# Four-layer cross-attention and recurrent mixing block over a batch of sixteen

A Trainium2 kernel in raw Bass, and a series of changes to it. Each change is traced through the code, then its result is given.

The kernel takes sixteen batch rows through three attention layers and one recurrent layer, two rows a turn, in a loop of eight turns that each engine runs on its own. The sync engine loads inputs and stores `OUT`; TensorE fills a ring of three PSUM banks plus separate PSUM buffers for scores, transposes and sums; ACT and DVE empty them; gpsimd builds the masked keys, the norm factors and the seeds of the scan. Order between engines comes from semaphores that are never reset: `done` adds to them, and `need` waits for `i * PER_TURN[name]` plus a count within the turn. Several buffers reused across turns are guarded by `need_last_turn`, and the names in `AHEAD` start one ahead through a preload on gpsimd.

## The inputs

The reference program's inputs, by name, type and shape:

~~~text
x: float32 [16, 128, 256]
ctx_2048: float32 [16, 128, 256]
mask_BxS2_ik0: int32 [16, 128]
mask_Bx1xSxS2_ff0: float32 [16, 1, 128, 128]
mask_BxS2_bf1: bool [16, 128]
L0_xattn_q_w: float32 [256, 256]
L0_xattn_q_b: float32 [256]
L0_xattn_kv_w: float32 [256, 512]
L0_xattn_kv_b: float32 [512]
L0_xattn_out_w: float32 [256, 256]
L0_xattn_out_b: float32 [256]
L0_xattn_postnorm_w: float32 [256]
L0_xattn_mlp_w1: float32 [256, 1024]
L0_xattn_mlp_b1: float32 [1024]
L0_xattn_mlp_w2: float32 [1024, 256]
L0_xattn_mlp_b2: float32 [256]
L1_xattn_Wq: float32 [256, 256]
L1_xattn_bq: float32 [256]
L1_xattn_Wk: float32 [256, 64]
L1_xattn_bk: float32 [64]
L1_xattn_Wv: float32 [256, 64]
L1_xattn_bv: float32 [64]
L1_xattn_Wo: float32 [256, 256]
L1_xattn_bo: float32 [256]
L1_xattn_gamma: float32 [256]
L1_xattn_beta: float32 [256]
L2_xattn_ln1_w: float32 [256]
L2_xattn_ln1_b: float32 [256]
L2_xattn_ln2_w: float32 [256]
L2_xattn_ln2_b: float32 [256]
L2_xattn_maa_x: float32 [256]
L2_xattn_maa_w: float32 [256]
L2_xattn_maa_k: float32 [256]
L2_xattn_maa_v: float32 [256]
L2_xattn_maa_r: float32 [256]
L2_xattn_maa_g: float32 [256]
L2_xattn_maa_w1: float32 [256, 160]
L2_xattn_maa_w2: float32 [5, 32, 256]
L2_xattn_time_decay: float32 [256]
L2_xattn_decay_w1: float32 [256, 64]
L2_xattn_decay_w2: float32 [64, 256]
L2_xattn_faaaa: float32 [32, 8, 1]
L2_xattn_Wr: float32 [256, 256]
L2_xattn_Wk: float32 [256, 256]
L2_xattn_Wv: float32 [256, 256]
L2_xattn_Wg: float32 [256, 256]
L2_xattn_Wo: float32 [256, 256]
L2_xattn_gn_w: float32 [256]
L2_xattn_gn_b: float32 [256]
L2_xattn_fmaa_k: float32 [256]
L2_xattn_fmaa_r: float32 [256]
L2_xattn_fWk: float32 [256, 256]
L2_xattn_fWr: float32 [256, 256]
L2_xattn_fWv: float32 [256, 256]
L3_xattn_Wq: float32 [256, 256]
L3_xattn_Wk: float32 [256, 256]
L3_xattn_Wv: float32 [256, 256]
L3_xattn_Wo: float32 [256, 256]
L3_xattn_ln_gamma: float32 [256]
L3_xattn_ln_beta: float32 [256]
L3_xattn_gate: float32 [1]
~~~

## The kernel

This version passes the check below. Parts that the changes do not touch are left out, as marked.

~~~python
from contextlib import ExitStack
import concourse.bass as bass
from concourse import mybir
F32 = mybir.dt.float32
I32 = mybir.dt.int32
U8 = mybir.dt.uint8
ALU = mybir.AluOpType
ACT = mybir.ActivationFunctionType
AX = mybir.AxisListType
P = 128
BATCH = 16
PAIR = 2
TURNS = BATCH // PAIR
C = 256
CT = C // P
T = PAIR * P
MLP = 4 * C
MT = MLP // P
LORA = 32
DECAY = 64
BIG = 1e30
HUGE = 3e38
# ... lines 23 to 27 left out
COLS = ["q0_b", "k0_b", "b1_0", "b1_1", "b1_2", "b1_3", "post_w", "q1_b", "k1_b", "ln1_w", "ln1_b", "maa_x",
        "maa_w", "maa_k", "maa_v", "maa_r", "maa_g", "decay", "bonus", "gn_w", "gn_b", "ln2_w", "ln2_b",
        "fmaa_k", "fmaa_r", "ln3_w", "ln3_b"]
ROWS = ["v0_b", "o0_b", "b2", "o1_b", "gamma", "beta", "v1_b"]
JOBS = [("xT", "A"), ("cT", "D"), ("q0", "D"), ("k0c", "A"), ("k0l", "A"), ("v0c", "D"), ("v0l", "D"),
# ... lines 33 to 36 left out
        ("mw", "D"), ("mk", "D"), ("mv", "D"), ("mr", "D"), ("mg", "D"), ("d1", "A"), ("d2", "A"),
        ("k2", "A"), ("v2", "D"), ("r2", "A"), ("g2", "A"), ("bonus", "D")] + \
       [(f"vr{n}", "D") for n in range(8)] + \
       [("yT", "A"), ("ynT", "A"), ("o2", "D"), ("xcT", "A"), ("fr", "A"), ("fk", "A"), ("fv", "D"),
        ("x4T", "A"), ("q3", "A"), ("sum3", "A"), ("o3", "D")]
BANKS = 3
NAMES = [n for n, _ in JOBS]
EVACS = {e: [n for n, by in JOBS if by == e] for e in "AD"}
NJ = {0: 16, 1: 16, 3: 8}
FIRST = {0: 0, 1: 16, 3: 32}
NJOBS = sum(NJ.values())
def attention_jobs(layer):
    if layer == 0:
        return [(ct, bb, j) for ct in range(CT) for bb in range(PAIR) for j in range(0, 8, 2)]
    if layer == 3:
        return [(ct, bb, j) for bb in range(PAIR) for ct in range(CT) for j in (0, 4)]
    return [(gp, bb, half * 8 + ct * 4) for bb in range(PAIR) for ct in range(CT)
            for gp in range(2) for half in range(2)]
PER_TURN = dict(
    x_in=16, c_in=16, m0_in=16, m1_in=16, m3_in=16, s0_in=32,
    product=len(JOBS), emptied_A=len(EVACS["A"]), emptied_D=len(EVACS["D"]),
    scores=NJOBS, masked=NJOBS, exps=NJOBS, turned=NJOBS, turned_D=NJOBS // 2, turned_A=NJOBS // 2,
    pv=NJOBS, summed=3, attn=3, mask_bias=3, keys0=16, keys1=16, keys3=16,
    stats3=1, stats1=1, stats2=1, stats4=1, rstd3=1, rstd0=1, rstd1=1, rstd2=1, rstd4=1, rstd_g=1,
    cn=1, xo=1, xb2=1, ssq=1, hn=1, xb1=1, n1=1, x2=1, n2=1,
    xxx=1, xf=5, w=1, ruk=1, seed=8, scan=8, z=8,
    gathered=8, y=1, yc=1, sq=1, gvar=1, yn=1, y2=1, n4=1, xk2=1, xr2=1, kk=1, x4=1, out_done=16,
    dve=0, pool=0, state_cols=1)
PER_TURN.update(dve=12, pool=7)
AHEAD = {"attn", "cn", "emptied_A", "emptied_D", "exps", "keys3", "mask_bias", "masked", "out_done", "pv",
         "seed", "turned", "turned_A", "turned_D", "xb2"}
def build(nc, x, ctx, m0, m1, m3, wl0, wl1, wl2, wl3, cols, rows, gate, out):
    x = x.rearrange("(n b) t c -> n t b c", b=PAIR)
    out = out.rearrange("(n b) t c -> n t b c", b=PAIR)
    ctx_in = ctx.rearrange("(n b) t c -> n t b c", b=PAIR)
    state_in = ctx.rearrange("(n b) t c -> n b (t c)", b=PAIR)[:, :, 2 * C:10 * C]\
        .rearrange("n b (k p j) -> n b p k j", k=CT, j=8)
    m0 = m0.rearrange("(n b) s -> n b s", b=PAIR)
    m3 = m3.rearrange("(n b) s -> n b s", b=PAIR)
    m1 = m1.rearrange("(n b) l s -> n l b s", b=PAIR)
    with ExitStack() as st:
        def sb(name, shape, dt=F32):
            return st.enter_context(nc.sbuf_tensor(name, [P] + shape, dt))
        def sem(name):
            return st.enter_context(nc.semaphore(name))
        def weights(prefix, table, total):
            tile = sb(prefix, [total])
            at, views = 0, {}
            for n, (kt, width) in table.items():
                views[n] = tile[:, at:at + kt * width].rearrange("p (k n) -> p k n", k=kt)
                at += kt * width
            assert at == total
            return tile, views
        def width(table):
            return sum(a * b for a, b in table.values())
# ... lines 92 to 96 left out
        rowt = sb("rowt", [len(ROWS), C])
        col = {n: [colt[:, k, ct:ct + 1] for ct in range(CT)] for k, n in enumerate(COLS)}
        row = {n: rowt[:, k, :] for k, n in enumerate(ROWS)}
        gate_t = sb("gate_t", [2])
# ... lines 101 to 107 left out
        minus_half = sb("minus_half", [64])
        slot = [sb(f"slot{n}", [512]) for n in range(1, 23)]
        def tm(n):
            return slot[n - 1][:, :].rearrange("p (b c) -> p b c", b=PAIR)
        def cm(n):
            return slot[n - 1][:, :].rearrange("p (k t) -> p k t", k=CT)
        X, CX = tm(1), tm(2)
        xT, cT, aT, CN = cm(3), cm(4), cm(5), tm(6)
        Q = cm(7)
        XO, XB2, H, HN, nT, X1, XB1 = tm(8), tm(9), tm(10), tm(11), cm(12), tm(13), tm(14)
        x1T, attnT, sumT, Y1, X2 = cm(3), cm(15), cm(16), tm(8), tm(9)
        sx, xxx, tT = cm(18), cm(12), cm(19)
        tmp = [cm(20), cm(21)]
        xf = [cm(3), cm(4), cm(5), cm(6), cm(10)]
        dT, w0 = cm(13), cm(12)
        rT, kT, vT, gT = cm(7), cm(14), cm(15), cm(16)
        ruk, Dv, y, yt, yc, sq, yn = cm(3), cm(4), cm(5), tm(6), tm(10), tm(20), tm(21)
        y2a, y2, X3, sxc, xk2, xr2 = cm(12), cm(13), tm(8), cm(18), cm(19), cm(20)
        rr, kk0, kk, tmpv, X4, x4T, OUT = tm(21), cm(10), cm(6), tm(5), tm(9), cm(3), tm(22)
        B16 = tm(20)
        EW = tm(11)
        shifted = sb("shifted", [CT, PAIR, P + 1])
        wP = sb("wP", [CT, PAIR, P + 1])
        state_cols = sb("state_cols", [CT, PAIR, 2])
        k0T = sb("k0T", [CT, PAIR, 2 * P])
# ... lines 133 to 144 left out
        mb3 = sb("mb3", [PAIR, P])
        s0 = sb("s0", [PAIR, CT, 8])
        S = sb("S", [2, 512])
        E = sb("E", [2, 512])
        ET = sb("ET", [4, 4, P])
        nmax = sb("nmax", [4, 4])
        esum = {l: sb(f"esum{l}", [PAIR, 32]) for l in (0, 1, 3)}
        einv = {l: sb(f"einv{l}", [PAIR, 32]) for l in (0, 1, 3)}
        n_scan = 4 * PAIR * (P + 1)
        kv = keysA[:, 0:n_scan].rearrange("p (u a b t) -> p u a b t", u=2, a=2, b=PAIR)
        SS = keysA[:, n_scan:2 * n_scan].rearrange("p (u a b t) -> p u a b t", u=2, a=2, b=PAIR)
        Z = keysA[:, 2 * n_scan:2 * n_scan + 4 * T].rearrange("p (u a t) -> p u a t", u=2, a=2)
        bst = sb("bst", [PAIR, 6])
        mv = {n: sb(f"mv{n}", [PAIR, 2]) for n in (3, 1, 2, 4)}
        rs = {n: sb(f"rs{n}", [PAIR]) for n in (0, 3, 1, 2, 4)}
        veps = sb("veps", [64])
        ssq = sb("ssq", [PAIR])
        gsum = sb("gsum", [64])
        gvar = sb("gvar", [64])
        grs = sb("grs", [64])
        junk = tm(21)
        ring = [st.enter_context(nc.psum_tensor(f"ring{n}", [P, 512], F32)) for n in range(BANKS)]
        psS = [st.enter_context(nc.psum_tensor(f"psS{n}", [P, 512], F32)) for n in range(2)]
        psT = [st.enter_context(nc.psum_tensor(f"psT{n}", [P, 4, P], F32)) for n in range(2)]
        psO = st.enter_context(nc.psum_tensor("psO", [P, CT, T], F32))
        sems = {n: sem("s_" + n) for n in PER_TURN}
        s_w = sem("weights_in")
        s_const = sem("s_const")
        s_setup = sem("s_setup")
        s_setup_d = sem("s_setup_d")
        waited_in, i_reg = {}, {}
        seen = {n: 0 for n in PER_TURN}
        def done(ins, name, by=1):
            ins.then_inc(sems[name], by)
            seen[name] += by
            return seen[name]
        def need(eng, i, name, k=None):
            eng.wait_ge(sems[name], i * PER_TURN[name] + (PER_TURN[name] if k is None else k) + (name in AHEAD))
        def need_plain(eng, i, *signals):
            held = waited_in[eng]
            for (n, k), reg in zip(signals, held):
                eng.reg_mul(reg, i_reg[eng], PER_TURN[n])
                eng.reg_add(reg, reg, (PER_TURN[n] if k is None else k) + (n in AHEAD))
            counts = [(sems[n], reg) for (n, k), reg in zip(signals, held)]
            eng.wait_ge(s_w, 7 * 16)
            for s, count in counts:
                eng.wait_ge(s, count)
        def count_of(name):
            by = dict(JOBS)[name]
            return "emptied_" + by, EVACS[by].index(name) + 1
        def need_last_turn(eng, i, name):
            assert name in AHEAD
            eng.wait_ge(sems[name], i * PER_TURN[name] + 1)
        def bank(name, three=None):
            b = ring[NAMES.index(name) % BANKS][:, :]
            return b.rearrange("p (a b) -> p a b", a=2)
        def emptied(eng, i, name):
            by = dict(JOBS)[name]
            need(eng, i, "emptied_" + by, EVACS[by].index(name) + 1)
        def produced(eng, i, name):
            need(eng, i, "product", NAMES.index(name) + 1)
        block = st.enter_context(nc.Block())
        @block.sync
        def _(sp):
            sp.dma_start(W0t[:, :], wl0).then_inc(s_w, 16)
            sp.dma_start(colt[:, :, :], cols).then_inc(s_w, 16)
            sp.dma_start(rowt[:, :, :], rows.partition_broadcast(P)).then_inc(s_w, 16)
            sp.dma_start(gate_t[:, 0:1], gate.partition_broadcast(P)).then_inc(s_w, 16)
            sp.dma_start(W3t[:, :], wl3).then_inc(s_w, 16)
            sp.dma_start(W1t[:, :], wl1).then_inc(s_w, 16)
            sp.dma_start(W2t[:, :], wl2).then_inc(s_w, 16)
            with sp.Fori(0, TURNS) as i:
                need_last_turn(sp, i, "xb2")
                sp.dma_start(X, x[i]).then_inc(sems["x_in"], 16)
                need_last_turn(sp, i, "cn")
                sp.dma_start(CX, ctx_in[i]).then_inc(sems["c_in"], 16)
                need_last_turn(sp, i, "mask_bias")
                sp.dma_start(m0i[:, :, :], m0[i].partition_broadcast(P)).then_inc(sems["m0_in"], 16)
                sp.dma_start(m3i[:, :, :], m3[i].partition_broadcast(P)).then_inc(sems["m3_in"], 16)
                need_last_turn(sp, i, "masked")
                sp.dma_start(mb1[:, :, :], m1[i]).then_inc(sems["m1_in"], 16)
                need_last_turn(sp, i, "seed")
                for bb in range(PAIR):
                    sp.dma_start(s0[:, bb, :, :], state_in[i][bb]).then_inc(sems["s0_in"], 16)
                emptied(sp, i, "o3")
                sp.dma_start(out[i], OUT).then_inc(sems["out_done"], 16)
            sp.wait_ge(sems["out_done"], TURNS * 16 + 1)
        @block.tensor
        def _(pe):
            pe.wait_ge(s_setup_d, 4)
            pe.wait_ge(s_w, 7 * 16)
            with pe.Fori(0, TURNS) as i:
                def start(name):
                    n = NAMES.index(name)
                    if n >= BANKS:
                        emptied(pe, i, NAMES[n - BANKS])
                    else:
                        need_last_turn(pe, i, "emptied_A")
                        need_last_turn(pe, i, "emptied_D")
                    return bank(name)
                def transposes(name, src):
                    b = start(name)
                    for a in range(2):
                        for c in range(2):
                            m = pe.transpose(b[:, c, a * P:(a + 1) * P], src[:, a, c * P:(c + 1) * P], ident[:, :])
                    done(m, "product")
                def channel_major(name, w, src, tiles=2, m0=0):
                    b = start(name)
                    kt = w.shape[1]
                    for a in range(tiles):
                        for k in range(kt):
                            m = pe.matmul(b[:, a, :], w[:, k, m0 + a * P:m0 + (a + 1) * P], src[:, k, :],
                                          start=(k == 0), stop=(k == kt - 1))
                    done(m, "product")
                def token_major(name, src, w):
                    b = start(name)
                    kt, n = w.shape[1], w.shape[2]
                    for bb in range(PAIR):
                        for k in range(kt):
                            m = pe.matmul(b[:, bb, 0:n], src[:, k, bb * P:(bb + 1) * P], w[:, k, :],
                                          start=(k == 0), stop=(k == kt - 1))
                    done(m, "product")
                def attention(layer, keys, V):
                    jobs = attention_jobs(layer)
                    f = FIRST[layer]
                    def scores(n):
                        t, bb, j = jobs[n]
                        if f + n >= 2:
                            need(pe, i, "masked", f + n - 1)
                        else:
                            need_last_turn(pe, i, "masked")
                        if layer == 0:
                            need(pe, i, "keys0", t * 8 + j + 2)
                            rhs = keys[t][:, j:j + 2, bb, :]
                        else:
                            need(pe, i, f"keys{layer}", j + 4 if layer == 1 else t * 8 + j + 4)
                            rhs = keys[t][:, j:j + 4, bb * P:(bb + 1) * P]
                        done(pe.matmul(psS[(f + n) % 2][:, :], Q[:, t, bb * P:(bb + 1) * P], rhs,
                                       start=True, stop=True), "scores")
                    def turn(n):
                        g = f + n
                        need(pe, i, "exps", g + 1)
                        if g >= 2:
                            need(pe, i, "turned_D" if g % 2 == 0 else "turned_A", g // 2)
                        else:
                            need_last_turn(pe, i, "turned_D" if g % 2 == 0 else "turned_A")
                        for k in range(4):
                            m = pe.transpose(psT[g % 2][:, k, :], E[:, g % 2, k * P:(k + 1) * P], ident[:, :])
                        done(m, "turned")
# ... lines 294 to 418 left out
                def spread_v(u):
                    ct, j = u // 4, 2 * (u % 4)
                    b = start(f"vr{u}")
                    for a in range(2):
                        m = pe.matmul(b[:, a, :], spread[:, j + a, :], vT[:, ct, :], start=True, stop=True)
                    done(m, "product")
                def gather_y(u):
                    ct, j = u // 4, 2 * (u % 4)
                    need(pe, i, "z", u + 1)
                    for a in range(2):
                        m = pe.matmul(psO[:, ct, :], gather[:, j + a, :], Z[:, u % 2, a, :],
                                      start=(j + a == 0), stop=(j + a == 7), skip_group_check=True)
                    done(m, "gathered")
# ... lines 432 to 461 left out
        def _(act):
            act.wait_ge(s_w, 7 * 16)
            act.activation(gate_t[:, 1:2], gate_t[:, 0:1], ACT.Tanh).then_inc(s_setup, 1)
            with act.Fori(0, TURNS) as i:
                def copy_out(name, dst):
                    produced(act, i, name)
                    done(act.activation(dst, bank(name), ACT.Copy), "emptied_A")
                def affine(name, dsts, scale, bias, func=ACT.Identity):
                    produced(act, i, name)
                    for a, d in enumerate(dsts):
                        kw = {}
                        if bias is not None:
                            kw["bias"] = bias[a]
                        if scale is not None:
                            kw["scale"] = scale[a]
                        ins = act.activation(d, bank(name)[:, a, :] if len(d.shape) == 2 else
                                             bank(name)[:, a, :].rearrange("p (b t) -> p b t", b=PAIR), func, **kw)
                    done(ins, "emptied_A")
                def attention(layer):
                    jobs = attention_jobs(layer)
                    f = FIRST[layer]
                    def exps(n):
                        g = f + n
                        t, bb, j = jobs[n]
                        need(act, i, "masked", g + 1)
                        if g >= 2:
                            need(act, i, "turned", g - 1)
                        else:
                            need_last_turn(act, i, "turned")
                        heads = 2 if layer == 0 else 4
                        w = 512 // heads
                        for h in range(heads):
                            jj = j + h
                            if layer == 1:
                                at = (jj % 8) * 4 + 2 * t + jj // 8
                            else:
                                at = t * 8 + (jj % 4) * 2 + jj // 4
                            ins = act.activation(E[:, g % 2, h * w:(h + 1) * w], S[:, g % 2, h * w:(h + 1) * w],
                                                 ACT.Exp, bias=nmax[:, g % 4, h:h + 1], scale=-1.0,
                                                 accum_out=esum[layer][:, bb, at:at + 1])
                        done(ins, "exps")
                    def unturn(n):
                        g = f + n
                        if g % 2 == 0:
                            return
                        need(act, i, "turned", g + 1)
                        if g >= 4:
                            need(act, i, "pv", g - 3)
                        else:
                            need_last_turn(act, i, "pv")
                        done(act.activation(ET[:, g % 4, :, :], psT[g % 2][:, :, :], ACT.Copy), "turned_A")
                    for n in range(len(jobs) + 3):
                        if n < len(jobs):
                            exps(n)
                        if 0 <= n - 3 < len(jobs):
                            unturn(n - 3)
                    copy_out(f"sum{layer}", sumT)
                copy_out("xT", xT)
                affine("k0c", [k0T[:, a, :, 0:P] for a in range(CT)], None, col["k0_b"])
                affine("k0l", [k0T[:, a, :, P:2 * P] for a in range(CT)], None, col["k0_b"])
                affine("aT", [aT[:, a, :] for a in range(CT)], col["ln3_w"], col["ln3_b"])
                need_last_turn(act, i, "keys3")
                copy_out("k3", k3T[:, :, :])
                attention(0)
                emptied(act, i, "o0")
                for bb in range(PAIR):
                    ins = act.activation(junk[:, bb, :], H[:, bb, :], ACT.Square, accum_out=ssq[:, bb:bb + 1])
                done(ins, "ssq")
                need(act, i, "rstd0")
                for bb in range(PAIR):
                    ins = act.activation(HN[:, bb, :], H[:, bb, :], ACT.Copy, scale=rs[0][:, bb:bb + 1])
                done(ins, "hn")
                for u in range(4):
                    affine(f"u{u}", [hT[:, 2 * u + a, :] for a in range(2)], None, col[f"b1_{u}"],
                           ACT.Gelu_apprx_tanh)
                copy_out("x1T", x1T)
                produced(act, i, "k1")
                done(act.activation(k1T[:, :], bank("k1")[:, 0, :], ACT.Identity, bias=col["k1_b"][0]), "emptied_A")
                attention(1)
                affine("xaT", [shifted[:, a, :, 1:P + 1] for a in range(CT)], col["ln1_w"], col["ln1_b"])
                produced(act, i, "t")
                act.activation(tT[:, 0, :], bank("t")[:, 0, :], ACT.Tanh)
                done(act.activation(tT[0:LORA, 1, :], bank("t")[0:LORA, 1, :], ACT.Tanh), "emptied_A")
                produced(act, i, "d1")
                done(act.activation(dT[0:DECAY, 0, :], bank("d1")[0:DECAY, 0, :], ACT.Tanh), "emptied_A")
                affine("d2", [w0[:, a, :] for a in range(CT)], None, col["decay"], ACT.Exp)
                need(act, i, "emptied_A", EVACS["A"].index("d2") + 1)
                for a in range(CT):
                    ins = act.activation(wP[:, a, :, 1:P + 1], w0[:, a, :].rearrange("p (b t) -> p b t", b=PAIR),
                                         ACT.Exp, scale=-1.0)
                done(ins, "w")
                copy_out("k2", kT)
                copy_out("r2", rT)
                produced(act, i, "g2")
                done(act.activation(gT, bank("g2"), ACT.Silu), "emptied_A")
                copy_out("yT", yt)
                need(act, i, "yc")
                done(act.activation(sq, yc, ACT.Square), "sq")
                affine("ynT", [y2a[:, a, :] for a in range(CT)], col["gn_w"], col["gn_b"])
                affine("xcT", [shifted[:, a, :, 1:P + 1] for a in range(CT)], col["ln2_w"], col["ln2_b"])
                produced(act, i, "fr")
                done(act.activation(rr, bank("fr"), ACT.Sigmoid), "emptied_A")
                produced(act, i, "fk")
                done(act.activation(kk0, bank("fk"), ACT.Relu), "emptied_A")
                emptied(act, i, "fk")
                done(act.activation(kk, kk0, ACT.Square), "kk")
                copy_out("x4T", x4T)
                produced(act, i, "q3")
                done(act.activation(Q, bank("q3"), ACT.Copy, scale=0.25), "emptied_A")
                attention(3)
        @block.vector
        def _(dve):
# ... lines 574 to 583 left out
            for j in range(8):
                dve.tensor_scalar(spread[:, j, :].rearrange("p (a b) -> p a b", b=8),
                                  head8[:, :].unsqueeze(2).to_broadcast([P, 16, 8]), lane8[:, j:j + 1], None,
                                  ALU.mult)
            for j in range(8):
# ... lines 589 to 595 left out
            with dve.Fori(0, TURNS) as i:
                def step(ins):
                    need(dve, i, "dve", done(ins, "dve"))
                def norm_stats(src, n):
                    for bb in range(PAIR):
                        ins = dve.bn_stats(bst[:, bb, :], src[:, bb, :])
                    need_plain(dve, i, ("dve", done(ins, "dve")))
                    for bb in range(PAIR):
                        ins = dve.bn_aggr(mv[n][:, bb, :], bst[:, bb, :])
                    done(ins, f"stats{n}")
                def normalise(dst, src, n, name):
                    need(dve, i, f"stats{n}")
                    need(dve, i, f"rstd{n}")
                    for bb in range(PAIR):
                        ins = dve.tensor_scalar(dst[:, bb, :], src[:, bb, :], mv[n][:, bb, 0:1],
                                                rs[n][:, bb:bb + 1], ALU.subtract, ALU.mult)
                    done(ins, name)
                def add_out(name, dst, add, sig):
                    produced(dve, i, name)
                    done(dve.tensor_tensor(dst, bank(name), add, ALU.add), "emptied_D")
                def attention(layer, bias):
                    jobs = attention_jobs(layer)
                    f = FIRST[layer]
                    def mask(n):
                        g = f + n
                        t, bb, j = jobs[n]
                        need_plain(dve, i, ("scores", g + 1), ("exps", g - 1 if g >= 2 else 0))
                        heads = 2 if layer == 0 else 4
                        w = 512 // heads
                        for h in range(heads):
                            ins = dve.tensor_tensor_reduce(S[:, g % 2, h * w:(h + 1) * w],
                                                           psS[g % 2][:, h * w:(h + 1) * w], bias[:, bb, :],
                                                           -1.0, HUGE, ALU.add, ALU.min,
                                                           nmax[:, g % 4, h:h + 1])
                        done(ins, "masked")
                    def unturn(n):
                        g = f + n
                        if g % 2 == 1:
                            return
                        need(dve, i, "turned", g + 1)
                        if g >= 4:
                            need(dve, i, "pv", g - 3)
                        else:
                            need_last_turn(dve, i, "pv")
                        done(dve.tensor_copy(ET[:, g % 4, :, :], psT[g % 2][:, :, :]), "turned_D")
                    for n in range(len(jobs) + 3):
                        if n < len(jobs):
                            mask(n)
                        if 0 <= n - 3 < len(jobs):
                            unturn(n - 3)
                    need(dve, i, "exps", f + len(jobs))
                    heads = 16 if layer != 1 else 32
                    inv = einv[layer][:, :, 0:heads]
                    step(dve.reciprocal(inv, esum[layer][:, :, 0:heads]))
                    done(dve.tensor_copy(EW.rearrange("p b (h d) -> p b h d", h=heads),
                                         inv.unsqueeze(3).to_broadcast([P, PAIR, heads, C // heads])), "summed")
                    emptied(dve, i, f"sum{layer}")
                    need(dve, i, "pv", f + len(jobs))
                    done(dve.tensor_tensor(attnT, psO[:, :, :], sumT, ALU.mult), "attn")
# ... lines 655 to 722 left out
                def token_shift(state_col, dst):
                    step(dve.tensor_copy(shifted[:, :, :, 0:1], state_cols[:, :, :, state_col:state_col + 1]))
                    step(dve.tensor_tensor(dst.rearrange("p k (b t) -> p k b t", b=PAIR), shifted[:, :, :, 0:P],
                                           shifted[:, :, :, 1:P + 1], ALU.subtract))
                def now(a):
                    return shifted[:, a, :, 1:P + 1]
                def halves(ap):
                    return ap.rearrange("p (b t) -> p b t", b=PAIR)
# ... lines 731 to 755 left out
                for u in range(8):
                    ct = u // 4
                    produced(dve, i, f"vr{u}")
                    if u >= 2:
                        need(dve, i, "scan", u - 1)
                    need(dve, i, "seed", u + 1)
                    k_ = kT[:, ct, :].rearrange("p (b t) -> p b t", b=PAIR).unsqueeze(1)\
                        .to_broadcast([P, 2, PAIR, P])
                    done(dve.tensor_tensor(kv[:, u % 2, :, :, 1:P + 1],
                                           bank(f"vr{u}").rearrange("p a (b t) -> p a b t", b=PAIR), k_,
                                           ALU.mult), "emptied_D")
                    emptied(dve, i, f"vr{u}")
                    if u >= 2:
                        need(dve, i, "z", u - 1)
                    for a in range(2):
                        ins = dve.tensor_tensor_scan(SS[:, u % 2, a, :, :].rearrange("p b t -> p (b t)"),
                                                     wP[:, ct, :, :].rearrange("p b t -> p (b t)"),
                                                     kv[:, u % 2, a, :, :].rearrange("p b t -> p (b t)"),
                                                     0.0, ALU.mult, ALU.add)
                    done(ins, "scan")
                need(dve, i, "gathered")
                done(dve.tensor_tensor(y, psO[:, :, :], Dv, ALU.add), "y")
# ... lines 778 to 789 left out
                produced(dve, i, "o2")
                done(dve.tensor_tensor(X3, bank("o2"), X2, ALU.add), "emptied_D")
                emptied(dve, i, "o2")
                norm_stats(X3, 4)
# ... lines 794 to 796 left out
                for name, dst in (("fmaa_r", xr2), ("fmaa_k", xk2)):
                    for a in range(CT):
                        ins = dve.scalar_tensor_tensor(halves(dst[:, a, :]), halves(sxc[:, a, :]), col[name][a],
                                                       now(a), ALU.mult, ALU.add)
                    done(ins, "xr2" if name == "fmaa_r" else "xk2")
                produced(dve, i, "fv")
                emptied(dve, i, "fr")
                done(dve.tensor_tensor(tmpv, bank("fv"), rr, ALU.mult), "emptied_D")
                emptied(dve, i, "fv")
                done(dve.tensor_tensor(X4, tmpv, X3, ALU.add), "x4")
                attention(3, mb3[:, :, :])
                produced(dve, i, "o3")
                need(dve, i, "x4")
                need_last_turn(dve, i, "out_done")
                done(dve.scalar_tensor_tensor(OUT, bank("o3"), gate_t[:, 1:2], X4, ALU.mult, ALU.add), "emptied_D")
                dve.reg_add(i_reg[dve], i_reg[dve], 1)
        @block.gpsimd
        def _(pool):
            for name in sorted(AHEAD):
                pool.sem_inc(sems[name], 1)
            pool.memset(ident[:, :], 0.0).then_inc(s_const, 1)
            pool.wait_ge(s_const, 1)
            pool.affine_select(out=ident[:, :], in_=ident[:, :], compare_op=ALU.not_equal, fill=1.0, base=0,
                               pattern=[[-1, P]], channel_multiplier=1).then_inc(s_const, 1)
            for buf in (gather, V0, V1, V3, wP):
                shape = buf.shape
                flat = buf[tuple(slice(None) for _ in shape)]
                pool.memset(flat, 0.0)
            pool.memset(minus_half[:, :], -0.5).then_inc(s_const, 1)
            pool.wait_ge(s_w, 7 * 16)
            pool.wait_ge(s_setup_d, 3)
            waited_in[pool] = [pool.alloc_register(f"count{n}_pool") for n in range(3)]
            i_reg[pool] = pool.alloc_register("turn_pool")
            pool.reg_mov(i_reg[pool], 0)
            with pool.Fori(0, TURNS) as i:
                def step(ins):
                    need(pool, i, "pool", done(ins, "pool"))
                def power(dst, var, scale, eps, name):
                    n = dst.shape[1]
                    step(pool.tensor_scalar(veps[:, 0:n], var, scale, eps, ALU.mult, ALU.add))
                    done(pool.tensor_tensor(dst, veps[:, 0:n], minus_half[:, 0:n], ALU.pow), name)
                need_plain(pool, i, ("stats3", None))
                power(rs[3][:, :], mv[3][:, :, 1], 1.0, 1e-5, "rstd3")
                need(pool, i, "x_in")
                done(pool.tensor_tensor(XO, X, row["o0_b"].unsqueeze(1).to_broadcast([P, PAIR, C]), ALU.add), "xo")
                done(pool.tensor_tensor(XB2, X, row["b2"].unsqueeze(1).to_broadcast([P, PAIR, C]), ALU.add), "xb2")
                need_plain(pool, i, count_of("k0l"))
                for ct, keys in ((0, keysA), (1, keysB)):
                    for j in range(8):
                        done(pool.tensor_scalar(keys[:, j * 512:(j + 1) * 512],
                                                k0T[:, ct, :, :].rearrange("p b s -> p (b s)"),
                                                head16[:, j // 4, j % 4:j % 4 + 1], None, ALU.mult), "keys0")
                need_plain(pool, i, ("ssq", None))
                power(rs[0][:, :], ssq[:, :], 1.0 / C, 1e-6, "rstd0")
                emptied(pool, i, "m2")
                done(pool.tensor_tensor(XB1, X1, row["o1_b"].unsqueeze(1).to_broadcast([P, PAIR, C]), ALU.add),
                     "xb1")
                need_plain(pool, i, count_of("k1"))
                for j in range(16):
                    done(pool.tensor_scalar(keysA[:, j * T:(j + 1) * T], k1T[:, :], head8[:, j:j + 1], None,
                                            ALU.mult), "keys1")
                need_plain(pool, i, count_of("k3"), ("product", NAMES.index("m2") + 1))
                for ct in range(CT):
                    for j in range(8):
                        done(pool.tensor_scalar(keysB[:, (ct * 8 + j) * T:(ct * 8 + j + 1) * T], k3T[:, ct, :],
                                                head16[:, j // 4, j % 4:j % 4 + 1], None, ALU.mult), "keys3")
                need_plain(pool, i, ("stats1", None))
                power(rs[1][:, :], mv[1][:, :, 1], 1.0, 1e-6, "rstd1")
                need(pool, i, "n1")
                step(pool.tensor_tensor(B16, HN, row["gamma"].unsqueeze(1).to_broadcast([P, PAIR, C]), ALU.mult))
                done(pool.tensor_tensor(X2, B16, row["beta"].unsqueeze(1).to_broadcast([P, PAIR, C]), ALU.add), "x2")
                need_plain(pool, i, ("stats2", None))
                power(rs[2][:, :], mv[2][:, :, 1], 1.0, 1e-5, "rstd2")
                for f in range(5):
                    emptied(pool, i, ("mw", "mk", "mv", "mr", "mg")[f])
                    for a in range(CT):
                        ins = pool.tensor_tensor(xf[f][:, a, :].rearrange("p (b t) -> p b t", b=PAIR),
                                                 tmp[f % 2][:, a, :].rearrange("p (b t) -> p b t", b=PAIR),
                                                 shifted[:, a, :, 1:P + 1], ALU.add)
                    done(ins, "xf")
                need(pool, i, "s0_in")
                emptied(pool, i, "r2")
                for u in range(9):
                    if u < 8:
                        if u >= 2:
                            need(pool, i, "scan", u - 1)
                        ct, j = u // 4, 2 * (u % 4)
                        done(pool.tensor_tensor(kv[:, u % 2, :, :, 0],
                                                s0[:, :, ct, j:j + 2].rearrange("p b j -> p j b"),
                                                wP[:, :, :, 0], ALU.add), "seed")
                    if u >= 1:
                        v = u - 1
                        ct = v // 4
                        need(pool, i, "scan", v + 1)
                        if v >= 2:
                            need(pool, i, "gathered", v - 1)
                        for a in range(2):
                            ins = pool.tensor_tensor(Z[:, v % 2, a, :].rearrange("p (b t) -> p b t", b=PAIR),
                                                     SS[:, v % 2, a, :, 0:P],
                                                     rT[:, ct, :].rearrange("p (b t) -> p b t", b=PAIR), ALU.mult)
                        done(ins, "z")
                need_plain(pool, i, ("gvar", None))
                power(grs[:, :], gvar[:, :], 1.0 / 8, 1e-5, "rstd_g")
                emptied(pool, i, "ynT")
                done(pool.tensor_tensor(y2, y2a, gT, ALU.mult), "y2")
                need_plain(pool, i, ("stats4", None))
                power(rs[4][:, :], mv[4][:, :, 1], 1.0, 1e-5, "rstd4")
                pool.reg_add(i_reg[pool], i_reg[pool], 1)
        assert all(seen[k] in (PER_TURN[k], 0) for k in seen), {k: (v, PER_TURN[k]) for k, v in seen.items()}
def kernel(**inputs):
    import numpy as np
    import concourse.bacc as bacc
    from concourse.bass_utils import run_bass_kernel_spmd
    a = {k: np.ascontiguousarray(v) for k, v in inputs.items()}
    def l(n, k):
        return a[f"L{n}_xattn_{k}"]
    def tiles(w):
        return w.reshape(-1, P, w.shape[1]).transpose(1, 0, 2).reshape(P, -1)
    def pad(w):
        return np.concatenate([w, np.zeros((P - w.shape[0], w.shape[1]), w.dtype)], 0) if w.shape[0] < P else w
    def column(v):
        return v.reshape(-1, P).T
    kvw = l(0, "kv_w").reshape(C, C, 2)
    kvb = l(0, "kv_b").reshape(C, 2)
    wl0 = dict(q=l(0, "q_w"), k=kvw[:, :, 0], v=kvw[:, :, 1], o=l(0, "out_w"), w1=l(0, "mlp_w1"), w2=l(0, "mlp_w2"))
    def by_group(w):
        return w.reshape(-1, 8, 4, 8).transpose(0, 2, 1, 3).reshape(-1, C)
    wl1 = dict(q=by_group(l(1, "Wq")), k=np.concatenate([l(1, "Wk")] * 2, 1), v=l(1, "Wv"), o=l(1, "Wo"))
    m2 = l(2, "maa_w2")
    wl2 = dict(m1=l(2, "maa_w1"), d1=l(2, "decay_w1"), r=l(2, "Wr").T, k=l(2, "Wk").T, v=l(2, "Wv").T,
               g=l(2, "Wg").T, o=l(2, "Wo").T, fr=l(2, "fWr").T, fk=l(2, "fWk").T, fv=l(2, "fWv").T,
               m2=m2[0:4].reshape(P, C), m2g=pad(m2[4]), d2=pad(l(2, "decay_w2")))
    wl3 = {k: l(3, "W" + k).T for k in "qkvo"}
    b1 = l(0, "mlp_b1").reshape(4, C)
    cols = dict(q0_b=l(0, "q_b"), k0_b=kvb[:, 0], b1_0=b1[0], b1_1=b1[1], b1_2=b1[2], b1_3=b1[3],
                post_w=l(0, "postnorm_w"), q1_b=by_group(l(1, "bq"))[0], k1_b=np.concatenate([l(1, "bk")] * 4),
                ln1_w=l(2, "ln1_w"), ln1_b=l(2, "ln1_b"), maa_x=l(2, "maa_x"), maa_w=l(2, "maa_w"),
                maa_k=l(2, "maa_k"), maa_v=l(2, "maa_v"), maa_r=l(2, "maa_r"), maa_g=l(2, "maa_g"),
                decay=l(2, "time_decay"), bonus=l(2, "faaaa").reshape(C), gn_w=l(2, "gn_w"), gn_b=l(2, "gn_b"),
                ln2_w=l(2, "ln2_w"), ln2_b=l(2, "ln2_b"), fmaa_k=l(2, "fmaa_k"), fmaa_r=l(2, "fmaa_r"),
                ln3_w=l(3, "ln_gamma"), ln3_b=l(3, "ln_beta"))
    rows = dict(v0_b=kvb[:, 1], o0_b=l(0, "out_b"), b2=l(0, "mlp_b2"), o1_b=l(1, "bo"), gamma=l(1, "gamma"),
                beta=l(1, "beta"), v1_b=np.concatenate([l(1, "bv")] * 4))
    arrays = dict(
        x=a["x"], ctx=a["ctx_2048"], m0=a["mask_BxS2_ik0"], m1=a["mask_Bx1xSxS2_ff0"].reshape(BATCH, P, P),
        m3=a["mask_BxS2_bf1"].view(np.uint8),
        wl0=np.concatenate([tiles(wl0[k]) for k in W_L0], 1), wl1=np.concatenate([tiles(wl1[k]) for k in W_L1], 1),
        wl2=np.concatenate([tiles(wl2[k]) for k in W_L2], 1), wl3=np.concatenate([tiles(wl3[k]) for k in W_L3], 1),
        cols=np.stack([column(cols[k]) for k in COLS], 1), rows=np.stack([rows[k] for k in ROWS])[None],
        gate=l(3, "gate").reshape(1, 1))
    nc = bacc.Bacc("TRN2", target_bir_lowering=False, num_devices=1)
    arrays = {f"in_{k}": np.ascontiguousarray(v) for k, v in arrays.items()}
    args = [nc.dram_tensor(k, v.shape, mybir.dt.from_np(v.dtype), kind="ExternalInput").ap()
            for k, v in arrays.items()]
    out = nc.dram_tensor("out", (BATCH, P, C), F32, kind="ExternalOutput").ap()
    build(nc, *args, out)
    return run_bass_kernel_spmd(nc, [arrays], core_ids=[0]).results[0]["out"]
~~~

## The check

Each version is built for the chip and then run in the instruction-level simulator with its race detector on. The run must end, and the outputs must be finite and agree with the reference within bounds. A version can fail by a data race (a PSUM bank conflict among them), a semaphore race, a deadlock, NaN or inf, wrong values, a read of memory that it has not written, or a refusal by the build. The simulator fills memory that was never written with NaN and refuses most reads of bytes that still belong to an earlier tile.

## Change 1, to the kernel above

This one passes the check and is taken as given; a later change starts from it.

~~~diff
--- before.py
+++ after.py
@@ -193,8 +193,7 @@
             by = dict(JOBS)[name]
             return "emptied_" + by, EVACS[by].index(name) + 1
         def need_last_turn(eng, i, name):
-            assert name in AHEAD
-            eng.wait_ge(sems[name], i * PER_TURN[name] + 1)
+            eng.wait_ge(sems[name], i * PER_TURN[name])
         def bank(name, three=None):
             b = ring[NAMES.index(name) % BANKS][:, :]
             return b.rearrange("p (a b) -> p a b", a=2)
~~~

## Change 2, on top of change 1

~~~diff
--- before.py
+++ after.py
@@ -63,8 +63,6 @@
     gathered=8, y=1, yc=1, sq=1, gvar=1, yn=1, y2=1, n4=1, xk2=1, xr2=1, kk=1, x4=1, out_done=16,
     dve=0, pool=0, state_cols=1)
 PER_TURN.update(dve=12, pool=7)
-AHEAD = {"attn", "cn", "emptied_A", "emptied_D", "exps", "keys3", "mask_bias", "masked", "out_done", "pv",
-         "seed", "turned", "turned_A", "turned_D", "xb2"}
 def build(nc, x, ctx, m0, m1, m3, wl0, wl1, wl2, wl3, cols, rows, gate, out):
     x = x.rearrange("(n b) t c -> n t b c", b=PAIR)
     out = out.rearrange("(n b) t c -> n t b c", b=PAIR)
@@ -179,12 +177,12 @@
             seen[name] += by
             return seen[name]
         def need(eng, i, name, k=None):
-            eng.wait_ge(sems[name], i * PER_TURN[name] + (PER_TURN[name] if k is None else k) + (name in AHEAD))
+            eng.wait_ge(sems[name], i * PER_TURN[name] + (PER_TURN[name] if k is None else k))
         def need_plain(eng, i, *signals):
             held = waited_in[eng]
             for (n, k), reg in zip(signals, held):
                 eng.reg_mul(reg, i_reg[eng], PER_TURN[n])
-                eng.reg_add(reg, reg, (PER_TURN[n] if k is None else k) + (n in AHEAD))
+                eng.reg_add(reg, reg, PER_TURN[n] if k is None else k)
             counts = [(sems[n], reg) for (n, k), reg in zip(signals, held)]
             eng.wait_ge(s_w, 7 * 16)
             for s, count in counts:
@@ -227,7 +225,7 @@
                     sp.dma_start(s0[:, bb, :, :], state_in[i][bb]).then_inc(sems["s0_in"], 16)
                 emptied(sp, i, "o3")
                 sp.dma_start(out[i], OUT).then_inc(sems["out_done"], 16)
-            sp.wait_ge(sems["out_done"], TURNS * 16 + 1)
+            sp.wait_ge(sems["out_done"], TURNS * 16)
         @block.tensor
         def _(pe):
             pe.wait_ge(s_setup_d, 4)
@@ -811,8 +809,6 @@
                 dve.reg_add(i_reg[dve], i_reg[dve], 1)
         @block.gpsimd
         def _(pool):
-            for name in sorted(AHEAD):
-                pool.sem_inc(sems[name], 1)
             pool.memset(ident[:, :], 0.0).then_inc(s_const, 1)
             pool.wait_ge(s_const, 1)
             pool.affine_select(out=ident[:, :], in_=ident[:, :], compare_op=ALU.not_equal, fill=1.0, base=0,
@@ -901,7 +897,7 @@
                 need_plain(pool, i, ("stats4", None))
                 power(rs[4][:, :], mv[4][:, :, 1], 1.0, 1e-5, "rstd4")
                 pool.reg_add(i_reg[pool], i_reg[pool], 1)
-        assert all(seen[k] in (PER_TURN[k], 0) for k in seen), {k: (v, PER_TURN[k]) for k, v in seen.items()}
+        print({k: (seen[k], PER_TURN[k]) for k in seen if seen[k] != PER_TURN[k]})
 def kernel(**inputs):
     import numpy as np
     import concourse.bacc as bacc
~~~

The change deletes `AHEAD`, its preload on gpsimd and the matching offset in every wait shown, and prints count mismatches instead of asserting. Two things are to be checked: whether every threshold in `need`, `need_plain`, `need_last_turn` and the final `out_done` wait matches a semaphore starting at zero, and whether first-turn waits at zero, such as `exps` in `mask`, guard nothing already written.

Every semaphore now starts at 0, and the diff changes no `done` call and no `PER_TURN` entry. A count of k within turn i therefore brings a semaphore to `i * PER_TURN[name] + k`, which is what `need` asks for. `need_plain` forms the same number from `i_reg`, raised by one at the end of each turn. `need_last_turn` asks for `i * PER_TURN[name]`, all signals of the turns before and none of its own, so it closes no circle. Eight stores add 8 × 16 = 128 to `out_done`, and `TURNS * 16` is 128. Every printed threshold fits a zero start.

On turn 0, `mask` at g = 0 and 1 waits for zero `exps` and writes `S[:, 0]` and `S[:, 1]`, whose reader on ACT first waits for `masked` at g + 1. At g = 2 the threshold is 1, so the first reader of `S[:, 0]` has finished. On turn 1 the zero becomes 16 + 16 + 8 = 40, every `exps` of turn 0. Likewise the first load of `X`, the first three ring banks and the first `OUT` replace nothing still in use.

Verdict: it passes the check.

Result: the version passed the check.

## Change 3, on top of change 2

~~~diff
--- before.py
+++ after.py
@@ -62,7 +62,7 @@
     xxx=1, xf=5, w=1, ruk=1, seed=8, scan=8, z=8,
     gathered=8, y=1, yc=1, sq=1, gvar=1, yn=1, y2=1, n4=1, xk2=1, xr2=1, kk=1, x4=1, out_done=16,
     dve=0, pool=0, state_cols=1)
-PER_TURN.update(dve=12, pool=7)
+PER_TURN.update(dve=26, pool=6)
 def build(nc, x, ctx, m0, m1, m3, wl0, wl1, wl2, wl3, cols, rows, gate, out):
     x = x.rearrange("(n b) t c -> n t b c", b=PAIR)
     out = out.rearrange("(n b) t c -> n t b c", b=PAIR)
@@ -160,7 +160,7 @@
         gsum = sb("gsum", [64])
         gvar = sb("gvar", [64])
         grs = sb("grs", [64])
-        junk = tm(21)
+        junk = slot[20][:, 0:C]
         ring = [st.enter_context(nc.psum_tensor(f"ring{n}", [P, 512], F32)) for n in range(BANKS)]
         psS = [st.enter_context(nc.psum_tensor(f"psS{n}", [P, 512], F32)) for n in range(2)]
         psT = [st.enter_context(nc.psum_tensor(f"psT{n}", [P, 4, P], F32)) for n in range(2)]
@@ -522,7 +522,7 @@
                 attention(0)
                 emptied(act, i, "o0")
                 for bb in range(PAIR):
-                    ins = act.activation(junk[:, bb, :], H[:, bb, :], ACT.Square, accum_out=ssq[:, bb:bb + 1])
+                    ins = act.activation(junk, H[:, bb, :], ACT.Square, accum_out=ssq[:, bb:bb + 1])
                 done(ins, "ssq")
                 need(act, i, "rstd0")
                 for bb in range(PAIR):
@@ -869,16 +869,13 @@
                                                  tmp[f % 2][:, a, :].rearrange("p (b t) -> p b t", b=PAIR),
                                                  shifted[:, a, :, 1:P + 1], ALU.add)
                     done(ins, "xf")
-                need(pool, i, "s0_in")
-                emptied(pool, i, "r2")
                 for u in range(9):
                     if u < 8:
                         if u >= 2:
-                            need(pool, i, "scan", u - 1)
+                                        need(pool, i, "scan", u - 1)
                         ct, j = u // 4, 2 * (u % 4)
-                        done(pool.tensor_tensor(kv[:, u % 2, :, :, 0],
-                                                s0[:, :, ct, j:j + 2].rearrange("p b j -> p j b"),
-                                                wP[:, :, :, 0], ALU.add), "seed")
+                        done(pool.tensor_copy(kv[:, u % 2, :, :, 0],
+                                              s0[:, :, ct, j:j + 2].rearrange("p b j -> p j b")), "seed")
                     if u >= 1:
                         v = u - 1
                         ct = v // 4
~~~

The change sets `PER_TURN` to `dve=26, pool=6`, shares one `junk` half between both squares, drops the `s0_in` and `r2` waits, and seeds `kv` by copy. Two things are to be checked: whether the `dve` and `pool` entries equal the increments each turn makes, and whether gpsimd's reads of `s0` and `rT` remain ordered after the writes that fill them.

Gpsimd calls `step` in six `power` calls and once for `B16`: seven increments against `pool=6`. The `dve` calls are untouched and their entry was 12, so turn 1's first `dve` wait would ask for 27 where 13 can come. On turn 0 the factor `i` is 0, and neither entry acts.

`start("vr0")` waits for `r2`, three jobs earlier, and `scan` follows `vr0`, so `rT` stays ordered. The copy from `s0` has lost gpsimd's wait for the loads, but it stands behind gpsimd's wait for `ssq`, so the squares come first.

`junk` is now `slot[20][:, 0:C]`, 256 columns without a `bb` index. On turn 0 ACT squares `H[:, 0, :]` into them, then `H[:, 1, :]` into the same ones. The only signal, `ssq`, hangs on the second, and no wait lies between. The Trainium skill's page "ScalarE: Activation LUTs" says back-to-back ACTIVATEs overlap, so the two writes to `slot21` are unordered, a race. The sums go to separate `ssq` columns and no printed line reads `junk`, so this overlap alone would not change the output.

Verdict: it fails with a data race.

Result: the version failed with a data race.

~~~text
RaceCondition: Single-core race (core 0)
WRITE(slot21) without proper synchronization with prior op WRITE(slot21) which is Activation instruction #51, but this WRITE is only synchronized with Activation instructions through #50.
Prior Instruction I-1506 : ACT Activation wait:S[s_emptied_D]>=R[Activation_tmp_1503] out=[dt.float32@slot21_set:[[512, 128], [1, 256]], dt.float32@ssq_set:[[2, 128], [1, 1]]] in=[dt.float32@slot10_set:[[512, 128], [1, 256]], 0, 1, 0] func=ActivationFunctionType.Square 
Current Instruction I-1507 : ACT Activation out=[dt.float32@slot21_set:[[512, 128], [1, 256]], dt.float32@ssq_set+1:[[2, 128], [1, 1]]] in=[dt.float32@slot10_set+256:[[512, 128], [1, 256]], 0, 1, 0] func=ActivationFunctionType.Square  update:S[s_ssq]++1
~~~

## Change 4, on top of change 2

~~~diff
--- before.py
+++ after.py
@@ -874,11 +874,10 @@
                 for u in range(9):
                     if u < 8:
                         if u >= 2:
-                            need(pool, i, "scan", u - 1)
+                                        need(pool, i, "scan", u - 1)
                         ct, j = u // 4, 2 * (u % 4)
-                        done(pool.tensor_tensor(kv[:, u % 2, :, :, 0],
-                                                s0[:, :, ct, j:j + 2].rearrange("p b j -> p j b"),
-                                                wP[:, :, :, 0], ALU.add), "seed")
+                        done(pool.tensor_copy(kv[:, u % 2, :, :, 0],
+                                              s0[:, :, ct, j:j + 2].rearrange("p b j -> p j b")), "seed")
                     if u >= 1:
                         v = u - 1
                         ct = v // 4
@@ -897,7 +896,7 @@
                 need_plain(pool, i, ("stats4", None))
                 power(rs[4][:, :], mv[4][:, :, 1], 1.0, 1e-5, "rstd4")
                 pool.reg_add(i_reg[pool], i_reg[pool], 1)
-        print({k: (seen[k], PER_TURN[k]) for k in seen if seen[k] != PER_TURN[k]})
+        assert all(seen[k] in (PER_TURN[k], 0) for k in seen), {k: (v, PER_TURN[k]) for k, v in seen.items()}
 def kernel(**inputs):
     import numpy as np
     import concourse.bacc as bacc
~~~

The change seeds `kv` with a `tensor_copy` from `s0` instead of adding `wP[:, :, :, 0]`, re-indents one wait, and restores the closing assert. Two things are to be checked: whether column 0 of `wP` is zero on every turn so that both forms give the same `kv` seed, and whether every `seen` count equals its `PER_TURN` entry or zero.

Setup on gpsimd runs `pool.memset(flat, 0.0)` over all of `wP`, shape `[CT, PAIR, P + 1]`, column 0 included. In the loop ACT writes `wP[:, a, :, 1:P + 1]`, columns 1 to 128. The scan relies on that zero too: it runs both batch rows as one line of 258 elements, and the factor at column 0 of row 1 has to erase row 0's state. The add therefore added 0.0, and the copy gives the same seed. It stands behind the same `s0_in` and `r2` waits. From u = 2 it also follows `scan` at u - 1, so scan u - 2 has read the half being rewritten; the re-indented wait is still the body of its `if`.

The seed's `done` runs for u = 0 to 7, eight times against `seed=8`; `z` runs for u = 1 to 8, also eight. Gpsimd's `step` runs in six `power` calls and once for `B16`, giving `pool=7`. `s0_in` and `out_done` rise by `then_inc` directly, so their `seen` is 0. All other `done` calls are those under the identical assert that closes the printed kernel.

Verdict: it passes the check.

Result: the version passed the check.
